# A change to a kernel

A Trainium2 kernel in Tile for eight cores. Each change is traced through the code before it is run; then its result is given, and at the end why.

## The inputs

From the reference program:

~~~python
kernel_name = 'mk_prb_d1_jaxref_r8_db2e30'
~~~

The reference program's inputs, by name, type and shape, before any split over the cores:

~~~text
L0_attn_x: bfloat16 [32, 256, 128]
L0_attn_ln1_g: bfloat16 [128]
L0_attn_ln1_b: bfloat16 [128]
L0_attn_ln2_g: bfloat16 [128]
L0_attn_ln2_b: bfloat16 [128]
L0_attn_rms_in_w: bfloat16 [128]
L0_attn_Wq: bfloat16 [128, 128]
L0_attn_Wk: bfloat16 [128, 128]
L0_attn_Wv: bfloat16 [128, 256]
L0_attn_conv_q_w: bfloat16 [128, 4]
L0_attn_conv_k_w: bfloat16 [128, 4]
L0_attn_conv_v_w: bfloat16 [256, 4]
L0_attn_Wa: bfloat16 [128, 4]
L0_attn_dt_bias: bfloat16 [4]
L0_attn_A_log: bfloat16 [4]
L0_attn_Wb: bfloat16 [128, 4]
L0_attn_Wg: bfloat16 [128, 256]
L0_attn_o_norm_w: bfloat16 [64]
L0_attn_Wo: bfloat16 [256, 128]
L0_attn_W2: bfloat16 [128, 128]
L0_attn_b2: bfloat16 [128]
L0_ffn_shared_up: bfloat16 [2, 64, 128]
L0_ffn_shared_down: bfloat16 [2, 128, 64]
L0_ffn_routed_up: bfloat16 [16, 64, 128]
L0_ffn_routed_down: bfloat16 [16, 128, 64]
L0_ffn_router_w: bfloat16 [16, 128]
~~~

## The kernel

This version passes the check below.

~~~python
import numpy as np
import ml_dtypes
import concourse.bass as bass
import concourse.tile as tile
from concourse import mybir
from concourse.kernels.custom_comms.mesh import tile_mesh_allgather_device
BF = mybir.dt.bfloat16
F32 = mybir.dt.float32
I32 = mybir.dt.int32
ALU = mybir.AluOpType
ACT = mybir.ActivationFunctionType
AX = mybir.AxisListType
PSUM = bass.MemoryType.PSUM
DRAM = bass.MemoryType.DRAM
LEVELS = (1, 2, 4, 8, 16, 32)
def input_shard_spec():
    return {"L0_attn_x": (("core_a", "core_b", "hbm"), None, None)}
def _consts():
    p = np.arange(128)
    q = np.arange(128)
    parts = {}
    parts["ident"] = np.eye(128)
    same = (p[:, None] // 64) == (q[None, :] // 64)
    parts["msj"] = same & (p[:, None] > q[None, :])
    parts["mcum"] = same & (p[:, None] <= q[None, :])
    i64 = np.arange(64)
    parts["mle"] = (p[:, None] % 64) <= i64[None, :]
    parts["neg"] = np.where(same & (q[None, :] >= p[:, None]), 0.0, -30000.0)
    parts["i64"] = (p[:, None] % 64) == i64[None, :]
    parts["i32"] = (p[:, None] % 32) == np.arange(32)[None, :]
    parts["chunk"] = (p[:, None] // 64) == np.arange(2)[None, :]
    lv = []
    for m in LEVELS:
        blk = np.arange(32) // m
        i = p % 64
        ok = ((i[:, None] // (2 * m)) == blk[None, :]) & ((i[:, None] % (2 * m)) >= m)
        diag = i[:, None] == (blk * 2 * m + np.arange(32) % m)[None, :]
        lv.append(np.where(ok, -1.0, 0.0) + diag)
    parts["lmask"] = np.concatenate(lv, 1)
    offs, cols, o = {}, [], 0
    for k, v in parts.items():
        offs[k] = (o, v.shape[1])
        cols.append(v.astype(np.float64))
        o += v.shape[1]
    return np.concatenate(cols, 1).astype(ml_dtypes.bfloat16), offs
def kernel(tc, ins, outs):
    import contextlib
    nc = tc.nc
    V, S, G, T, SY = nc.vector, nc.scalar, nc.gpsimd, nc.tensor, nc.sync
    carr, coff = _consts()
    cdram = nc.inline_tensor(carr, name="own_consts")
    low = np.tile((15 - np.arange(16)).astype(np.int32)[None, :], (128, 1))
    ldram = nc.inline_tensor(low, name="own_low")
    edram = nc.inline_tensor(np.tile(np.eye(128), (1, 8)).astype(ml_dtypes.bfloat16), name="own_eye")
    I = {k[3:]: v for k, v in ins.items()}
    NT = 8
    HV = (0, 1)
    es = contextlib.ExitStack()
    with es:
        cp = es.enter_context(tc.tile_pool(name="cp", bufs=1))
        dr = es.enter_context(tc.tile_pool(name="dr", bufs=1, space=DRAM))
        pp = [es.enter_context(tc.tile_pool(name="pp%d" % f, bufs=2, space=PSUM)) for f in HV]
        px = [es.enter_context(tc.tile_pool(name="px%d" % f, bufs=1, space=PSUM)) for f in HV]
        pf = es.enter_context(tc.tile_pool(name="pf", bufs=2, space=PSUM))
        def sb(shape, dt=BF, name=None, tag=None):
            return cp.tile(shape, dt, name=name, tag=tag or name)
        def two(shape, dt=BF, name=None):
            return [sb(shape, dt, name=name + str(f)) for f in HV]
        def dps(f, dt=F32, n=512):
            return pp[f].tile([128, n], dt, name="dps%d" % f, tag="dps%d" % f)
        def xps(f):
            return px[f].tile([128, 512], F32, name="xps%d" % f, tag="xps%d" % f)
        def fps(dt=F32, n=512):
            return pf.tile([128, n], dt, name="fps", tag="fps")
        def rsqrt(v, y, tmp, out=None):
            V.tensor_scalar(y.bitcast(I32), v.bitcast(I32), 1, None, ALU.logical_shift_right)
            V.tensor_scalar(y.bitcast(I32), y.bitcast(I32), -1.0, float(0x5F3759DF), ALU.mult, ALU.add)
            for it in range(2):
                V.tensor_tensor(tmp, y, y, ALU.mult)
                V.scalar_tensor_tensor(tmp, tmp, -0.5, v, ALU.mult, ALU.mult)
                V.scalar_tensor_tensor(y if out is None or it == 0 else out, tmp, 1.5, y, ALU.add, ALU.mult)
        x = two([128, 4, 128], name="x")
        xin = I["attn_x"][:, :, :].flatten_outer_dims().rearrange("(n p) d -> p n d", p=128)
        for f in HV:
            SY.dma_start(out=x[f][:], in_=xin[:, 4 * f:4 * f + 4, :])
        cst = sb([128, carr.shape[1]], name="cst")
        S.dma_start(out=cst[:], in_=cdram[:, :])
        C = {k: cst[:, o:o + n] for k, (o, n) in coff.items()}
        ident = C["ident"]
        def row_bcast(src, n, name, eng, dt=BF):
            t = sb([128, n], dt, name=name)
            eng.dma_start(out=t[:], in_=src[:].unsqueeze(0).to_broadcast([128, n]))
            return t
        g4 = sb([128, 4, 128], name="g4")
        SY.dma_start(out=g4[:], in_=I["attn_ln1_g"][:].unsqueeze(0).unsqueeze(0).to_broadcast([128, 4, 128]))
        b4 = sb([128, 4, 128], name="b4")
        S.dma_start(out=b4[:], in_=I["attn_ln1_b"][:].unsqueeze(0).unsqueeze(0).to_broadcast([128, 4, 128]))
        wqkv = sb([128, 512], name="wqkv")
        cw = sb([128, 512, 4], name="cw")
        rmsw = sb([128, 1], name="rmsw")
        SY.dma_start(out=rmsw[:], in_=I["attn_rms_in_w"][:].unsqueeze(1))
        for nm, a, b in (("q", 0, 128), ("k", 128, 256), ("v", 256, 512)):
            SY.dma_start(out=wqkv[:, a:b], in_=I["attn_W" + nm][:, :])
            src = I["attn_conv_%s_w" % nm][:, :].rearrange("c k -> (c k)")
            S.dma_start(out=cw[:, a:b, :].rearrange("p c k -> p (c k)"),
                        in_=src.unsqueeze(0).to_broadcast([128, (b - a) * 4]))
        wgab = sb([128, 264], name="wgab")
        SY.dma_start(out=wgab[:, 256:260], in_=I["attn_Wa"][:, :])
        SY.dma_start(out=wgab[:, 260:264], in_=I["attn_Wb"][:, :])
        dtb = row_bcast(I["attn_dt_bias"], 4, "dtb", SY)
        alog = row_bcast(I["attn_A_log"], 4, "alog", SY)
        SY.dma_start(out=wgab[:, 0:256], in_=I["attn_Wg"][:, :])
        rw = sb([16, 128], name="rw")
        SY.dma_start(out=rw[:], in_=I["ffn_router_w"][:, :])
        lowc = sb([128, 16], I32, name="lowc")
        SY.dma_start(out=lowc[:], in_=ldram[:, :])
        upn = sb([128, 9, 128], name="upn")
        SY.dma_start(out=upn[:, 0, :], in_=I["ffn_shared_up"][:, :, :].rearrange("s e h -> (s e) h"))
        SY.dma_start(out=upn[:, 1:9, :], in_=I["ffn_routed_up"][:, :, :].rearrange("(a b) e h -> (b e) a h", b=2))
        dnn = sb([128, 18, 64], name="dnn")
        SY.dma_start(out=dnn[:, 0:2, :], in_=I["ffn_shared_down"][:, :, :].rearrange("s h e -> h s e"))
        SY.dma_start(out=dnn[:, 2:18, :], in_=I["ffn_routed_down"][:, :, :].rearrange("s h e -> h s e"))
        wo = sb([128, 2, 128], name="wo")
        SY.dma_start(out=wo[:], in_=I["attn_Wo"][:, :].rearrange("(a p) d -> p a d", p=128))
        w2 = sb([128, 128], name="w2")
        SY.dma_start(out=w2[:], in_=I["attn_W2"][:, :])
        onw = sb([128, 1], name="onw")
        SY.dma_start(out=onw[0:64, :], in_=I["attn_o_norm_w"][:].unsqueeze(1))
        SY.dma_start(out=onw[64:128, :], in_=I["attn_o_norm_w"][:].unsqueeze(1))
        g2 = sb([128, 1], name="g2")
        SY.dma_start(out=g2[:], in_=I["attn_ln2_g"][:].unsqueeze(1))
        lb2 = sb([128, 1], name="lb2")
        SY.dma_start(out=lb2[:], in_=I["attn_ln2_b"][:].unsqueeze(1))
        b2 = sb([1, 128], name="b2")
        SY.dma_start(out=b2[:], in_=I["attn_b2"][:].unsqueeze(0))
        zero = sb([128, 512], name="zero")
        V.memset(zero[:].bitcast(F32), 0.0)
        warm = fps()
        for _ in range(36):
            T.matmul(warm[:], zero[:, 0:128], zero[:], start=True, stop=True)
        hT = two([128, 2, 259], name="hT")
        for f in HV:
            G.memset(hT[f][:, :, 0:3], 0.0)
        ones = sb([1, 128], name="ones")
        G.memset(ones[:], 1.0)
        dtb8 = sb([128, 8], F32, name="dtb8")
        G.memset(dtb8[:], 0.0)
        TT = [two([128, 2, 4, 128], name="TT%d_" % h) for h in range(4)]
        XB = [[two([128, 4, 128], name="X%d_%d_" % (k, h)) for h in range(4)] for k in range(2)]
        eye4 = edram[:, 0:512].rearrange("p (a i) -> p a i", a=4)
        for k in range(3):
            for f in HV:
                for h in range(4):
                    SY.dma_start(out=TT[h][f][:, 0] if k == 0 else XB[k - 1][h][f][:], in_=eye4)
        rms32 = sb([128, 1], F32, name="rms32")
        G.tensor_copy(rms32[:], rmsw[:])
        wtap = sb([128, 4, 512], name="wtap")
        for i in range(4):
            G.tensor_tensor(wtap[:, i, :], wqkv[:], cw[:, :, i], ALU.mult)
        G.tensor_copy(dtb8[:, 0:4], dtb[:])
        G.tensor_scalar(wgab[:, 260:264], wgab[:, 260:264], -1.0, None, ALU.mult)
        al = sb([128, 4], F32, name="al")
        xn = two([128, 4, 128], name="xn")
        xnT = two([128, 4, 128], name="xnT")
        qkv = two([128, 4, 512], name="qkv")
        gs = two([128, 2, 512], name="gs")
        g_all = sb([128, 8, 4], name="g_bf")
        g_bf = [g_all[:, 0:4, :], g_all[:, 4:8, :]]
        sb_all = sb([128, 8, 4], F32, name="sbeta")
        sbeta = [sb_all[:, 0:4, :], sb_all[:, 4:8, :]]
        eG = two([128, 40], F32, name="eG")
        last = [None, None, None, None]
        def htile(n, off=3):
            c = (n % 2) * 128 + off
            return hT[n // 4][:, (n % 4) // 2, c:c + 128]
        def norms(f):
            st = sb([128, 4, 6], F32, name="st%d" % f)
            mv = sb([128, 4, 2], F32, name="mv%d" % f)
            for n in range(4):
                V.bn_stats(out=st[:, n, :], in_=x[f][:, n, :])
            for n in range(4):
                V.bn_aggr(out=mv[:, n, :], in_=st[:, n, :])
            va = sb([128, 2, 4], F32, name="va%d" % f)
            s12 = sb([128, 2, 4], F32, name="s12%d" % f)
            ta = sb([128, 2, 4], F32, name="ta%d" % f)
            V.tensor_scalar(va[:, 0, :], mv[:, :, 1], 1e-5, None, ALU.add)
            V.tensor_scalar(va[:, 1, :], mv[:, :, 1], 1.0 + 1e-5, 1e-10, ALU.mult, ALU.add)
            rsqrt(va[:], s12[:], ta[:])
            h0 = sb([128, 4, 128], name="u%d" % f)
            h1 = sb([128, 4, 128], name="h1%d" % f)
            hsq = sb([128, 128], name="hsq%d" % f)
            rr = sb([128, 4], F32, name="rr%d" % f)
            for n in range(4):
                V.tensor_scalar(h0[:, n, :], x[f][:, n, :], mv[:, n, 0:1], s12[:, 1, n:n + 1], ALU.subtract, ALU.mult)
            V.tensor_tensor(h0[:], h0[:], g4[:], ALU.mult)
            V.tensor_tensor(h1[:], h0[:], b4[:], ALU.add)
            for n in range(4):
                S.activation(hsq[:], h1[:, n, :], ACT.Square, accum_out=rr[:, n:n + 1])
            V.tensor_scalar(rr[:], rr[:], 1.0 / 128, 1e-6, ALU.mult, ALU.add)
            r = sb([128, 4], F32, name="r%d" % f)
            tb_ = sb([128, 4], F32, name="tb%d" % f)
            rsqrt(rr[:], r[:], tb_[:])
            ps = dps(f, BF, 512)
            for n in range(4):
                h1_last = V.tensor_scalar(h1[:, n, :], h1[:, n, :], r[:, n:n + 1], None, ALU.mult)
                T.transpose(ps[:, n * 128:(n + 1) * 128], h1[:, n, :], ident)
            S.activation(hT[f][:, :, 3:259], ps[:].rearrange("p (b t) -> p b t", b=2), ACT.Copy, scale=rms32[:])
            if f == 1:
                S.activation(al[:], alog[:], ACT.Exp)
            nm = sb([128, 4], F32, name="nm%d" % f)
            V.scalar_tensor_tensor(nm[:], mv[:, :, 0], -1.0, s12[:, 0, :], ALU.mult, ALU.mult)
            return nm, s12, h1_last
        def xnorm(f, nm, s12):
            for n in range(4):
                S.activation(xn[f][:, n, :], x[f][:, n, :], ACT.Identity, bias=nm[:, n:n + 1], scale=s12[:, 0, n:n + 1])
            ps = fps(BF, 512)
            for n in range(4):
                T.transpose(ps[:, n * 128:(n + 1) * 128], xn[f][:, n, :], ident)
            S.activation(xnT[f][:].rearrange("p n t -> p (n t)"), ps[:], ACT.Copy)
        D = [two([128, 512], name="D%d_" % h) for h in range(4)]
        ab = xps(0)
        zs = {k: sb([128, 8, 8], F32, name="z_" + k) for k in ("z", "a", "w", "y", "e", "d")}
        def gates():
            z, za, w1, y0, ey, dn = (zs[k] for k in ("z", "a", "w", "y", "e", "d"))
            for n in range(8):
                T.matmul(ab[:, n * 8:(n + 1) * 8], htile(n), wgab[:, 256:264], start=True, stop=True)
            V.tensor_tensor(z[:], ab[:, 0:64].rearrange("p (n k) -> p n k", n=8), dtb8[:].unsqueeze(1).to_broadcast([128, 8, 8]), ALU.add)
            V.scalar_tensor_tensor(za[:], z[:], -1.0, z[:], ALU.mult, ALU.max)
            S.activation(za[:], za[:], ACT.Exp, scale=-1.0)
            V.tensor_scalar(w1[:], za[:], 2.0, None, ALU.add)
            V.reciprocal(w1[:], w1[:])
            V.scalar_tensor_tensor(y0[:], za[:], 2.0, w1[:], ALU.mult, ALU.mult)
            e = S.activation(ey[:], y0[:], ACT.Exp)
            V.scalar_tensor_tensor(dn[:], za[:], 1.0, ey[:], ALU.add, ALU.add)
            V.scalar_tensor_tensor(ey[:], za[:], 1.0, ey[:], ALU.add, ALU.subtract)
            V.reciprocal(dn[:], dn[:])
            V.scalar_tensor_tensor(ey[:], ey[:], 2.0, dn[:], ALU.mult, ALU.mult)
            V.scalar_tensor_tensor(ey[:], za[:], 0.02, ey[:], ALU.is_ge, ALU.mult)
            V.tensor_tensor(y0[:], y0[:], ey[:], ALU.add)
            V.scalar_tensor_tensor(z[:], z[:], 0.0, y0[:], ALU.max, ALU.add)
            V.scalar_tensor_tensor(g_all[:], z[:, :, 0:4], -1.0, al[:].unsqueeze(1).to_broadcast([128, 8, 4]), ALU.mult, ALU.mult)
            return e
        def decay(f):
            gflat = g_bf[f].rearrange("p n h -> p (n h)")
            cg = dps(f)
            T.matmul(cg[:, 0:16], C["mcum"], gflat, start=True, stop=True)
            T.matmul(cg[:, 16:32], C["msj"], gflat, start=True, stop=True)
            S.activation(eG[f][:, 0:32], cg[:, 0:32], ACT.Exp)
            rhsD = [sb([128, 4, 64], name="rhsD%d_%d" % (h, f)) for h in range(4)]
            for h in range(4):
                (G if h % 2 else V).tensor_tensor(
                    rhsD[h][:], C["mle"].unsqueeze(1).to_broadcast([128, 4, 64]),
                    g_bf[f][:, :, h:h + 1].to_broadcast([128, 4, 64]), ALU.mult)
            for h in range(4):
                ps = dps(f)
                T.matmul(ps[:], C["msj"], rhsD[h][:].unsqueeze(2).to_broadcast([128, 4, 2, 64]), start=True, stop=False)
                T.matmul(ps[:], ident, C["neg"].unsqueeze(1).to_broadcast([128, 4, 128]), start=False, stop=True)
                S.activation(D[h][f][:], ps[:], ACT.Exp)
        ediag = two([128, 8, 32], F32, name="ediag")
        def chunk_decay(f):
            gflat = g_bf[f].rearrange("p n h -> p (n h)")
            gexp = sb([128, 16, 32], name="gexp%d" % f)
            G.tensor_copy(gexp[:], gflat.unsqueeze(2).to_broadcast([128, 16, 32]))
            cg = dps(f)
            for n in range(4):
                T.matmul(cg[:, 2 * n:2 + 2 * n], gexp[:, 4 * n:4 * n + 4, :].rearrange("p h k -> p (h k)"), C["chunk"], start=True, stop=True)
            last[f] = S.activation(eG[f][:, 32:40], cg[:, 0:8], ACT.Exp)
            G.tensor_tensor(ediag[f][:], eG[f][:, 32:40].unsqueeze(2).to_broadcast([128, 8, 32]),
                            C["i32"].unsqueeze(1).to_broadcast([128, 8, 32]), ALU.mult)
        def silu2(dst, ps):
            last[3] = S.activation(dst, ps[:], ACT.Silu)
        def project(f):
            for n in range(4):
                ps = dps(f)
                for i in range(4):
                    T.matmul(ps[:], htile(4 * f + n, i), wtap[:, i, :], start=(i == 0), stop=(i == 3))
                silu2(qkv[f][:, n, :], ps)
        def gate_proj(f):
            for a in range(2):
                ps = fps()
                T.matmul(ps[:], wgab[:, a * 128:(a + 1) * 128], hT[f][:, :, 3:259], start=True, stop=True)
                silu2(gs[f][:, a, :], ps)
        kn = two([128, 4, 128], name="kn")
        qn = two([128, 4, 128], name="qn")
        qg = two([128, 4, 128], name="qg")
        kT = two([128, 4, 128], name="kT")
        qT_ = two([128, 4, 128], name="qT_")
        R = two([128, 4, 4, 96], name="R")
        PK = two([128, 4, 4, 192], name="PK")
        Lb = [two([128, 4, 128], name="Lb%d_" % h) for h in range(4)]
        def l2(f):
            qsq = sb([128, 4, 256], name="qsq%d" % f, tag="sq%d" % f)
            V.tensor_tensor(qsq[:], qkv[f][:, :, 0:256], qkv[f][:, :, 0:256], ALU.mult)
            ss = sb([128, 4, 8], F32, name="ss%d" % f)
            V.tensor_reduce(ss[:], qsq[:].rearrange("p n (h d) -> p n h d", d=32), axis=AX.X, op=ALU.add)
            V.tensor_scalar(ss[:], ss[:], 1e-6, None, ALU.add)
            rs = sb([128, 4, 8], F32, name="rs%d" % f)
            tr = sb([128, 4, 8], F32, name="tr%d" % f)
            rsqrt(ss[:], rs[:], tr[:])
            cq = sb([128, 4, 4], F32, name="cq%d" % f)
            V.tensor_scalar(cq[:], rs[:, :, 0:4], 32.0 ** -0.5, None, ALU.mult)
            return cq, rs
        def hv(t, a):
            return t[:, :, a:a + 128].rearrange("p n (h d) -> p n h d", d=32)
        def hb(c, d=32):
            return c.unsqueeze(3).to_broadcast([128, 4, 4, d])
        def scale(f, cq, rs):
            eGi = eG[f][:, 0:16].rearrange("p (n h) -> p n h", n=4)
            eGd = eG[f][:, 16:32].rearrange("p (n h) -> p n h", n=4)
            ck = sb([128, 4, 4], F32, name="ck%d" % f)
            V.tensor_tensor(ck[:], rs[:, :, 4:8], sbeta[f], ALU.mult)
            kn_last = V.tensor_tensor(hv(kn[f], 0), hv(qkv[f], 128), hb(ck[:]), ALU.mult)
            ps = dps(f, BF, 512)
            for n in range(4):
                T.transpose(ps[:, n * 128:(n + 1) * 128], kn[f][:, n, :], ident)
            S.activation(kT[f][:].rearrange("p n t -> p (n t)"), ps[:], ACT.Copy)
            ckd = sb([128, 4, 4], F32, name="ckd%d" % f)
            V.tensor_tensor(ckd[:], ck[:], eGd, ALU.mult)
            ckd2 = sb([128, 2, 4, 4], F32, name="ckd2%d" % f)
            V.tensor_tensor(ckd2[:].rearrange("p c n h -> p c (n h)"),
                            ckd[:].rearrange("p n h -> p (n h)").unsqueeze(1).to_broadcast([128, 2, 16]),
                            C["chunk"].unsqueeze(2).to_broadcast([128, 2, 16]), ALU.mult)
            ckg = sb([128, 4, 4], F32, name="ckg%d" % f)
            V.scalar_tensor_tensor(ckg[:], ck[:], -1.0, eGi, ALU.mult, ALU.mult)
            cqg = sb([128, 4, 4], F32, name="cqg%d" % f)
            V.tensor_tensor(cqg[:], cq[:], eGi, ALU.mult)
            G.tensor_tensor(hv(qn[f], 0), hv(qkv[f], 0), hb(cq[:]), ALU.mult)
            G.tensor_tensor(R[f][:, :, :, 0:32].rearrange("p h n d -> p n h d"), hv(qkv[f], 128), hb(ckg[:]), ALU.mult)
            G.tensor_tensor(R[f][:, :, :, 32:96].rearrange("p h n d -> p n h d"),
                            qkv[f][:, :, 256:512].rearrange("p n (h d) -> p n h d", d=64), hb(sbeta[f], 64), ALU.mult)
            G.tensor_tensor(hv(qg[f], 0), hv(qkv[f], 0), hb(cqg[:]), ALU.mult)
            for c in range(2):
                G.tensor_tensor(PK[f][:, :, :, 128 + 32 * c:160 + 32 * c].rearrange("p h n d -> p n h d"),
                                hv(qkv[f], 128), hb(ckd2[:, c]), ALU.mult)
            return kn_last
        def q_transpose(f):
            ps = dps(f, BF, 512)
            for n in range(4):
                T.transpose(ps[:, n * 128:(n + 1) * 128], qn[f][:, n, :], ident)
            S.activation(qT_[f][:].rearrange("p n t -> p (n t)"), ps[:], ACT.Copy)
        def kq(f, h, which):
            r = slice(32 * h, 32 * h + 32)
            ps = dps(f)
            for n in range(4):
                T.matmul(ps[:, n * 128:(n + 1) * 128], kT[f][r, n, :], (qT_ if which else kT)[f][r, n, :],
                         start=(n == 0), stop=True, skip_group_check=True, tile_position=(32 * h, 0))
            dst = PK[f][:, h, :, 0:128] if which else Lb[h][f][:]
            V.tensor_tensor(dst, ps[:].rearrange("p (n i) -> p n i", n=4),
                            D[h][f][:].rearrange("p (n i) -> p n i", n=4), ALU.mult)
            if not which:
                G.affine_select(out=dst, in_=dst, pattern=[[0, 4], [-1, 128]], compare_op=ALU.not_equal, fill=1.0, base=0, channel_multiplier=1)
        gB = sb([128, 8, 1024], name="gB")
        def router():
            ps = fps()
            rps = fps(BF, 1024)
            T.transpose(rps[:, 0:16], rw[:], ident[0:16, 0:16])
            rwT = sb([128, 16], name="rwT")
            V.tensor_copy(rwT[:], rps[:, 0:16])
            for n in range(NT):
                T.matmul(ps[:, n * 16:(n + 1) * 16], xnT[n // 4][:, n % 4, :], rwT[:], start=True, stop=True)
            lg = ps[:, 0:128].rearrange("p (n r) -> p n r", n=NT)
            mx = sb([128, NT], F32, name="mx")
            V.tensor_reduce(mx[:], lg, axis=AX.X, op=ALU.max)
            ee = sb([128, NT, 16], F32, name="ee")
            V.tensor_tensor(ee[:], lg, mx[:].unsqueeze(2).to_broadcast([128, NT, 16]), ALU.subtract)
            last[2] = S.activation(ee[:], ee[:], ACT.Exp)
            es_ = sb([128, NT], F32, name="es")
            V.tensor_reduce(es_[:], ee[:], axis=AX.X, op=ALU.add)
            V.reciprocal(es_[:], es_[:])
            eu = sb([128, NT, 16], F32, name="eu")
            V.tensor_scalar(eu[:].bitcast(I32), ee[:].bitcast(I32), -16, None, ALU.bitwise_and)
            V.tensor_tensor(eu[:].bitcast(I32), eu[:].bitcast(I32), lowc[:].unsqueeze(1).to_broadcast([128, NT, 16]), ALU.bitwise_or)
            m8 = sb([128, NT, 8], F32, name="m8")
            for n in range(NT):
                V.max(m8[:, n, :], eu[:, n, :])
            V.tensor_tensor(eu[:], eu[:], m8[:, :, 3:4].to_broadcast([128, NT, 16]), ALU.is_ge)
            V.tensor_tensor(ee[:], ee[:], eu[:], ALU.mult)
            gt = sb([128, NT, 16], name="gt")
            V.tensor_tensor(gt[:], ee[:], es_[:].unsqueeze(2).to_broadcast([128, NT, 16]), ALU.mult)
            gps = fps(BF, 1024)
            for n in range(NT):
                T.transpose(gps[0:16, n * 128:(n + 1) * 128], gt[:, n, :], ident)
            gT = sb([16, 1024], name="gT")
            V.tensor_copy(gT[:], gps[0:16, :])
            gdr = dr.tile([16, 1024], BF, name="gdr")
            SY.dma_start(out=gdr[:], in_=gT[:])
            gview = gdr[:].rearrange("(a b) t -> b a t", b=2)
            for e in range(2):
                SY.dma_start(out=gB[e * 64:(e + 1) * 64, :, :],
                             in_=gview[e].unsqueeze(0).to_broadcast([64, 8, 1024]))
        def cols(t, m, second):
            v = t.rearrange("p n (b s j) -> p (n b) s j", s=2, j=m)
            return v[:, :, 1 if second else 0, :]
        def level(lv, f, h, xp):
            m = LEVELS[lv]
            nb = 32 // m
            lm = C["lmask"][:, lv * 32:(lv + 1) * 32].rearrange("p (b j) -> p b j", j=m)
            end = m == 32
            tt = TT[h][f]
            X = tt[:, 0] if lv == 0 else XB[lv % 2][h][f][:]
            ps = xp[:, (h % 2) * 256:(h % 2) * 256 + 256]
            for n in range(4):
                src = ident.unsqueeze(1) if lv == 0 else tt[:, 0, n:n + 1, :]
                T.matmul(ps[:, n * 64:(n + 1) * 64], Lb[h][f][:, n, :], cols(src, m, False),
                         start=True, stop=True, skip_group_check=True)
            yield
            xf = cols(X, m, False)
            V.tensor_tensor(xf.rearrange("p (g b) j -> p g b j", b=nb),
                            ps.rearrange("p (g b j) -> p g b j", b=nb, j=m),
                            lm.unsqueeze(1).to_broadcast([128, 8, nb, m]), ALU.mult)
            if lv == 0:
                ps = dps(f, BF, 512)
                for n in range(4):
                    T.transpose(ps[:, n * 128:(n + 1) * 128], X[:, n, :], ident)
                S.activation(tt[:, 1].rearrange("p n i -> p (n i)"), ps[:], ACT.Copy)
                return
            ps = dps(f)
            for n in range(4):
                if not end:
                    T.matmul(ps[:, n * 64:(n + 1) * 64], tt[:, 1, n, :], cols(X[:, n:n + 1, :], m, False),
                             start=True, stop=True, skip_group_check=True)
                T.matmul(ps[:, 256 + n * 64:256 + (n + 1) * 64], X[:, n, :], cols(tt[:, 1, n:n + 1, :], m, True),
                         start=True, stop=True, skip_group_check=True)
            if end:
                S.activation(cols(tt[:, 1], m, True), ps[:, 256:512].rearrange("p (n j) -> p n j", j=m), ACT.Copy)
            else:
                base = tt[:].rearrange("p a n i -> p (a n i)")
                sel = bass.AP(base.tensor, base.offset, [list(base.ap[0]), [512 + m, 2], [2 * m, 8 * nb], [1, m]])
                S.activation(sel, ps[:].rearrange("p (a n j) -> p a n j", a=2, j=m), ACT.Copy)
            if 1 <= lv < 4:
                G.tensor_copy(xf.rearrange("p (g b) j -> p g b j", b=2 * nb),
                              cols(ident.unsqueeze(1), m, False).unsqueeze(1).to_broadcast([128, 4, 2 * nb, m]))
        def levels():
            for lv in range(6):
                for u in range(2):
                    for f in HV:
                        xp = xps(f)
                        run(level(lv, f, 2 * u, xp), level(lv, f, 2 * u + 1, xp))
                for f in HV:
                    if lv == 1:
                        q_transpose(f)
                    if lv in (2, 3):
                        for h in (2 * lv - 4, 2 * lv - 3):
                            kq(f, h, 1)
        Z = [sb([128, 4, 512], name="Z%d" % f, tag="qkv%d" % f)[:].rearrange("p a b -> p (a b)")[:, 0:1536].rearrange("p (h n d) -> p h n d", h=4, n=4) for f in HV]
        qT = two([128, 4, 128], name="qT")
        AT = two([128, 4, 2, 32], name="AT")
        Sb = two([128, 2, 3, 64], name="Sb")
        og = two([128, 2, 4, 128], name="og")
        osq = [sb([128, 2, 4, 128], name="osq%d" % f, tag="sq%d" % f) for f in HV]
        x1 = two([128, 4, 128], F32, name="x1")
        every_ = {}
        def back(f, n0, K):
            nt, tl = slice(n0, n0 + K), "%d_%d" % (f, n0)
            ns = range(n0, n0 + K)
            nb = K // 2
            hs = 4 // K
            for h0 in range(0, 4, hs):
                ps = dps(f)
                for h in range(h0, h0 + hs):
                    for n in ns:
                        o = ((h - h0) * K + n - n0) * 96
                        T.matmul(ps[:, o:o + 96], TT[h][f][:, 1, n, :], R[f][:, h, n, :],
                                 start=(o == 0), stop=True, skip_group_check=True)
                S.activation(Z[f][:, h0:h0 + hs, nt, :].rearrange("p h n d -> p h (n d)"),
                             ps[:, 0:384].rearrange("p (h d) -> p h d", h=hs), ACT.Copy)
            yield
            pB = xps(f)
            first = True
            for c, cn in ((0, ns), (1, ns[::2])):
                for k, n in enumerate(cn):
                    o = c * 64 * K + k * 64
                    for h in range(4):
                        T.matmul(pB[32 * h:32 * h + 32, o:o + 64], PK[f][:, h, n, 128 + 32 * c:160 + 32 * c], Z[f][:, h, n, 32:96],
                                 start=first, stop=True, skip_group_check=True, tile_position=(0, 32 * h))
                    first = False
            for m0 in range(n0, n0 + K, 2):
                ps = dps(f)
                for k in range(2):
                    n = m0 + k
                    T.matmul(ps[:, k * 192:k * 192 + 128], qg[f][:, n, :], ident, start=(k == 0), stop=False, skip_group_check=True)
                    for h in range(4):
                        T.matmul(ps[32 * h:32 * h + 32, k * 192:(k + 1) * 192], Z[f][:, h, n, 0:32], PK[f][:, h, n, :],
                                 start=False, stop=True, skip_group_check=True, tile_position=(0, 32 * h))
                pv = ps[:, 0:384].rearrange("p (n d) -> p n d", d=192)
                V.tensor_tensor(AT[f][:, m0:m0 + 2].rearrange("p n c d -> p n (c d)"), pv[:, :, 128:192],
                                ediag[f][:, 2 * m0:2 * m0 + 4, :].rearrange("p (n c) d -> p n (c d)", c=2), ALU.add)
                S.activation(qT[f][:, m0:m0 + 2, :], pv[:, :, 0:128], ACT.Copy)
            yield
            b0 = n0 // 2
            bs = slice(b0, b0 + nb)
            B0 = pB[:, 0:64 * K].rearrange("p (b s v) -> p b s v", s=2, v=64)
            B1 = pB[:, 64 * K:64 * K + 64 * nb].rearrange("p (b v) -> p b v", v=64)
            V.tensor_copy(Sb[f][:, bs, 0, :], B0[:, :, 0, :])
            for j, dst in ((1, B1), (2, B0[:, :, 1, :])):
                for b in range(nb):
                    for h in range(4):
                        r = slice(32 * h, 32 * h + 32)
                        n = n0 + 2 * b
                        a = AT[f][r, n, 1, :] if j == 1 else AT[f][r, n + 1, 0, :]
                        T.matmul(dst[r, b, :], a, Sb[f][r, b0 + b, j - 1, :], start=False, stop=True,
                                 skip_group_check=True, tile_position=(32 * h, 32 * h))
                V.tensor_copy(Sb[f][:, bs, j, :], dst)
                yield
            for hh in range(2):
                ps = dps(f)
                for k in range(2):
                    h = 2 * hh + k
                    for n in ns:
                        o = (n - n0) * 128
                        T.matmul(ps[64 * k:64 * k + 64, o:o + 128], Z[f][:, h, n, 32:96], PK[f][:, h, n, 0:128],
                                 start=(n == n0), stop=False, skip_group_check=True, tile_position=(0, 64 * k))
                for j in (1, 2, 3):
                    for b in range(nb):
                        for k in range(2):
                            h = 2 * hh + k
                            r = slice(32 * h, 32 * h + 32)
                            n, c = n0 + 2 * b + j // 2, j % 2
                            o = (n - n0) * 128 + c * 64
                            T.matmul(ps[64 * k:64 * k + 64, o:o + 64], Sb[f][r, b0 + b, j - 1, :],
                                     qT[f][r, n, c * 64:c * 64 + 64], start=False, stop=True, skip_group_check=True,
                                     tile_position=(32 * h, 64 * k))
                S.activation(osq[f][:, hh, nt, :].rearrange("p n t -> p (n t)"), ps[:, 0:128 * K], ACT.Square)
                V.tensor_tensor(og[f][:, hh, nt, :].rearrange("p n t -> p (n t)"), ps[:, 0:128 * K], gs[f][:, hh, 128 * n0:128 * (n0 + K)], ALU.mult)
            yield
            ps = dps(f)
            for n in ns:
                for hh in range(2):
                    o = (n - n0) * 4 + hh * 2
                    T.matmul(ps[:, o:o + 2], osq[f][:, hh, n, :], C["chunk"], start=True, stop=True)
            so = sb([128, 4 * K], F32, name="so" + tl)
            V.tensor_scalar(so[:], ps[:, 0:4 * K], 1.0 / 64, 1e-6, ALU.mult, ALU.add)
            ro = sb([128, 4 * K], F32, name="ro" + tl)
            rt = sb([128, 4 * K], F32, name="rt" + tl)
            rob = sb([128, 4 * K], name="rob" + tl)
            rsqrt(so[:], ro[:], rt[:], rob[:])
            yield
            for hh in range(2):
                ps = dps(f)
                for n in ns:
                    for k in range(2):
                        o = (n - n0) * 4 + hh * 2 + k
                        T.matmul(ps[64 * k:64 * k + 64, (n - n0) * 128:(n - n0 + 1) * 128],
                                 rob[:, o:o + 1].to_broadcast([128, 64]), ident, start=True, stop=True)
                ogv = og[f][:, hh, nt, :].rearrange("p n t -> p (n t)")
                V.tensor_tensor(ogv, ogv, ps[:, 0:128 * K], ALU.mult)
            yield
            xv = x1[f]
            W = 128 * K
            ps = dps(f)
            for n in ns:
                for hh in range(2):
                    o = (n - n0) * 128
                    T.matmul(ps[:, o:o + 128], og[f][:, hh, n, :], wo[:, hh, :], start=(hh == 0), stop=(hh == 1))
            V.tensor_tensor(xv[:, nt, :], ps[:, 0:W].rearrange("p (n d) -> p n d", n=K), xn[f][:, nt, :], ALU.add)
            st2 = sb([128, K, 6], F32, name="st2" + tl)
            mv2 = sb([128, K, 2], F32, name="mv2" + tl)
            for n in range(K):
                V.bn_stats(out=st2[:, n, :], in_=xv[:, n0 + n, :])
            for n in range(K):
                V.bn_aggr(out=mv2[:, n, :], in_=st2[:, n, :])
            yield
            v2 = sb([128, K], F32, name="v2" + tl)
            V.tensor_scalar(v2[:], mv2[:, :, 1], 1e-5, None, ALU.add)
            r2 = sb([128, K], F32, name="r2" + tl)
            t2 = sb([128, K], F32, name="t2" + tl)
            rsqrt(v2[:], r2[:], t2[:])
            yield
            h2 = sb([128, K, 128], name="h2" + tl)
            ps = dps(f, BF, 512)
            for n in range(K):
                V.tensor_scalar(h2[:, n, :], xv[:, n0 + n, :], mv2[:, n, 0:1], r2[:, n:n + 1], ALU.subtract, ALU.mult)
                T.transpose(ps[:, n * 128:(n + 1) * 128], h2[:, n, :], ident)
            h2T = sb([128, W], name="h2T" + tl)
            S.activation(h2T[:], ps[:, 0:W], ACT.Identity, bias=lb232[:], scale=g232[:])
            xvf = xv[:, nt, :].rearrange("p n d -> p (n d)")
            G.tensor_tensor(xvf, xvf, xs[f][:, 128 * n0:128 * n0 + W], ALU.add)
            ge = sb([128, W], name="ge" + tl)
            ps = dps(f)
            T.matmul(ps[:, 0:W], ones[:], b2[:].unsqueeze(1).to_broadcast([1, K, 128]), start=True, stop=False, skip_group_check=True)
            for n in range(K):
                T.matmul(ps[:, n * 128:(n + 1) * 128], h2T[:, n * 128:(n + 1) * 128], w2[:], start=False, stop=True, skip_group_check=True)
            with tc.issue_after(last[1].ins), tc.issue_after(last[2].ins):
                S.activation(ge[:], ps[:, 0:W], ACT.Gelu)
            mine = sb([128, W], name="mine" + tl)
            V.tensor_tensor(mine[:], ge[:], xvf, ALU.add)
            if f not in every_:
                every_[f] = sb([128, 9, 512], name="every%d" % f, tag="big%d" % f)
            every = every_[f][:].rearrange("p a b -> p (a b)")[:, 1024 * n0:1024 * n0 + 8 * W].rearrange("p (r w) -> p r w", r=8)
            tile_mesh_allgather_device(tc, every, mine[:], "R p f -> S p R f", replica_groups=[list(range(8))])
            for r in range(8):
                (SY if r % 2 == 0 else S).dma_start(out=ov[r][:, 4 * f + n0:4 * f + n0 + K, :], in_=every[:, r, :].rearrange("p (n d) -> p n d", n=K))
        ov = outs[0][:, :, :].flatten_outer_dims().rearrange("(r n p) d -> r p n d", r=8, p=128)
        upT = sb([128, 9, 128], name="upT")
        dnT = sb([128, 9, 128], name="dnT")
        onw32 = sb([128, 1], F32, name="onw32")
        g232 = sb([128, 1], F32, name="g232")
        lb232 = sb([128, 1], F32, name="lb232")
        act = [sb([128, 9, 512], name="act%d" % f, tag="big%d" % f) for f in HV]
        xs = two([128, 512], name="xs")
        def ffn_weights():
            dv = dnn[:].rearrange("p (a b) e -> p a (b e)", b=2)
            for src, dst in ((upn[:], upT), (dv, dnT)):
                for a0, a1 in ((0, 5), (5, 9)):
                    ps = fps(BF, 1024)
                    for a in range(a0, a1):
                        T.transpose(ps[:, (a - a0) * 128:(a - a0 + 1) * 128], src[:, a, :], ident)
                    S.activation(dst[:, a0:a1, :].rearrange("p a d -> p (a d)"), ps[:, 0:(a1 - a0) * 128], ACT.Copy)
            G.tensor_copy(onw32[:], onw[:])
            G.tensor_scalar(wo[:].rearrange("p a d -> p (a d)"), wo[:].rearrange("p a d -> p (a d)"), onw32[:], None, ALU.mult)
            G.tensor_copy(g232[:], g2[:])
            G.tensor_copy(lb232[:], lb2[:])
        def ffn(f):
            with tc.issue_after(last[1].ins), tc.issue_after(last[2].ins):
                for a in range(9):
                    ps = fps()
                    T.matmul(ps[:], upT[:, a, :], xnT[f][:].rearrange("p n t -> p (n t)"), start=True, stop=True)
                    S.activation(act[f][:, a, :], ps[:], ACT.Gelu)
                    if a > 0:
                        G.tensor_tensor(act[f][:, a, :], act[f][:, a, :], gB[:, a - 1, f * 512:(f + 1) * 512], ALU.mult)
            ps = fps()
            for n in range(4):
                for a in range(9):
                    T.matmul(ps[:, n * 128:(n + 1) * 128], act[f][:, a, n * 128:(n + 1) * 128], dnT[:, a, :], start=(a == 0), stop=(a == 8))
            V.tensor_tensor(xs[f][:], ps[:], x[f][:].rearrange("p n d -> p (n d)"), ALU.add)
        def run(*gens):
            gens = list(gens)
            while gens:
                for g in list(gens):
                    try:
                        next(g)
                    except StopIteration:
                        gens.remove(g)
        nm0, s0, _ = norms(0)
        nm1, s1, _ = norms(1)
        ey_exp = gates()
        with tc.issue_after(ey_exp.ins):
            for f in HV:
                project(f)
            for f in HV:
                gate_proj(f)
        with tc.issue_after(last[3].ins):
            S.activation(sb_all[:], zs["z"][:, :, 4:8], ACT.Exp, scale=-0.5)
            nr = []
            for f in HV:
                nr.append(l2(f))
            for f in HV:
                decay(f)
                scale(f, *nr[f])
                for h in range(4):
                    kq(f, h, 0)
            for f in HV:
                chunk_decay(f)
        xnorm(0, nm0, s0)
        xnorm(1, nm1, s1)
        with tc.issue_after(last[3].ins):
            router()
        levels()
        ffn_weights()
        ffn(0)
        ffn(1)
        run(back(0, 0, 2), back(0, 2, 2), back(1, 0, 2), back(1, 2, 2))
~~~

## The check

Each version is built for the chip and then run in the instruction-level simulator with its race detector on. The run must end, and the outputs must be finite and agree with the reference within bounds. A version can fail by a data race, a semaphore race, a deadlock, NaN or inf, wrong values, a read of memory that it has not written, or a refusal by the build. The simulator fills memory that was never written with NaN and refuses most reads of bytes that still belong to an earlier tile. Tile gives a tile its slot at its first write; tiles of one tag take their slots in the order in which the code first writes them, while other ready work may be reordered; a deadlock over slots is found when the kernel is built.

## Change 1, to the kernel above

~~~diff
--- before.py
+++ after.py
@@ -169,7 +169,7 @@
         sb_all = sb([128, 8, 4], F32, name="sbeta")
         sbeta = [sb_all[:, 0:4, :], sb_all[:, 4:8, :]]
         eG = two([128, 40], F32, name="eG")
-        last = [None, None, None, None]
+        last = [None] * 6
         def htile(n, off=3):
             c = (n % 2) * 128 + off
             return hT[n // 4][:, (n % 4) // 2, c:c + 128]
@@ -324,6 +324,8 @@
             V.scalar_tensor_tensor(ckg[:], ck[:], -1.0, eGi, ALU.mult, ALU.mult)
             cqg = sb([128, 4, 4], F32, name="cqg%d" % f)
             V.tensor_tensor(cqg[:], cq[:], eGi, ALU.mult)
+            return cqg, ckd2, ckg
+        def pool_copies(f, cq, cqg, ckd2, ckg):
             G.tensor_tensor(hv(qn[f], 0), hv(qkv[f], 0), hb(cq[:]), ALU.mult)
             G.tensor_tensor(R[f][:, :, :, 0:32].rearrange("p h n d -> p n h d"), hv(qkv[f], 128), hb(ckg[:]), ALU.mult)
             G.tensor_tensor(R[f][:, :, :, 32:96].rearrange("p h n d -> p n h d"),
@@ -332,7 +334,6 @@
             for c in range(2):
                 G.tensor_tensor(PK[f][:, :, :, 128 + 32 * c:160 + 32 * c].rearrange("p h n d -> p n h d"),
                                 hv(qkv[f], 128), hb(ckd2[:, c]), ALU.mult)
-            return kn_last
         def q_transpose(f):
             ps = dps(f, BF, 512)
             for n in range(4):
@@ -348,7 +349,7 @@
             V.tensor_tensor(dst, ps[:].rearrange("p (n i) -> p n i", n=4),
                             D[h][f][:].rearrange("p (n i) -> p n i", n=4), ALU.mult)
             if not which:
-                G.affine_select(out=dst, in_=dst, pattern=[[0, 4], [-1, 128]], compare_op=ALU.not_equal, fill=1.0, base=0, channel_multiplier=1)
+                last[4 + f] = G.affine_select(out=dst, in_=dst, pattern=[[0, 4], [-1, 128]], compare_op=ALU.not_equal, fill=1.0, base=0, channel_multiplier=1)
         gB = sb([128, 8, 1024], name="gB")
         def router():
             ps = fps()
@@ -430,18 +431,16 @@
             if 1 <= lv < 4:
                 G.tensor_copy(xf.rearrange("p (g b) j -> p g b j", b=2 * nb),
                               cols(ident.unsqueeze(1), m, False).unsqueeze(1).to_broadcast([128, 4, 2 * nb, m]))
-        def levels():
+        def levels(f):
             for lv in range(6):
                 for u in range(2):
-                    for f in HV:
-                        xp = xps(f)
-                        run(level(lv, f, 2 * u, xp), level(lv, f, 2 * u + 1, xp))
-                for f in HV:
-                    if lv == 1:
-                        q_transpose(f)
-                    if lv in (2, 3):
-                        for h in (2 * lv - 4, 2 * lv - 3):
-                            kq(f, h, 1)
+                    xp = xps(f)
+                    run(level(lv, f, 2 * u, xp), level(lv, f, 2 * u + 1, xp))
+                if lv == 1:
+                    q_transpose(f)
+                if lv in (2, 3):
+                    for h in (2 * lv - 4, 2 * lv - 3):
+                        kq(f, h, 1)
         Z = [sb([128, 4, 512], name="Z%d" % f, tag="qkv%d" % f)[:].rearrange("p a b -> p (a b)")[:, 0:1536].rearrange("p (h n d) -> p h n d", h=4, n=4) for f in HV]
         qT = two([128, 4, 128], name="qT")
         AT = two([128, 4, 2, 32], name="AT")
@@ -566,10 +565,12 @@
             t2 = sb([128, K], F32, name="t2" + tl)
             rsqrt(v2[:], r2[:], t2[:])
             yield
+            nm2 = sb([128, K], F32, name="nm2" + tl)
+            V.scalar_tensor_tensor(nm2[:], mv2[:, :, 0], -1.0, r2[:], ALU.mult, ALU.mult)
             h2 = sb([128, K, 128], name="h2" + tl)
             ps = dps(f, BF, 512)
             for n in range(K):
-                V.tensor_scalar(h2[:, n, :], xv[:, n0 + n, :], mv2[:, n, 0:1], r2[:, n:n + 1], ALU.subtract, ALU.mult)
+                S.activation(h2[:, n, :], xv[:, n0 + n, :], ACT.Identity, bias=nm2[:, n:n + 1], scale=r2[:, n:n + 1])
                 T.transpose(ps[:, n * 128:(n + 1) * 128], h2[:, n, :], ident)
             h2T = sb([128, W], name="h2T" + tl)
             S.activation(h2T[:], ps[:, 0:W], ACT.Identity, bias=lb232[:], scale=g232[:])
@@ -641,22 +642,29 @@
                 gate_proj(f)
         with tc.issue_after(last[3].ins):
             S.activation(sb_all[:], zs["z"][:, :, 4:8], ACT.Exp, scale=-0.5)
-            nr = []
+            nr, sc = [], []
             for f in HV:
                 nr.append(l2(f))
             for f in HV:
                 decay(f)
-                scale(f, *nr[f])
+                sc.append(scale(f, *nr[f]))
                 for h in range(4):
                     kq(f, h, 0)
+        levels(0)
+        with tc.issue_after(last[3].ins):
             for f in HV:
-                chunk_decay(f)
+                with tc.issue_after(last[4 + f].ins):
+                    pool_copies(f, nr[f][0], *sc[f])
+            with tc.issue_after(last[5].ins):
+                for f in HV:
+                    chunk_decay(f)
         xnorm(0, nm0, s0)
         xnorm(1, nm1, s1)
         with tc.issue_after(last[3].ins):
             router()
-        levels()
         ffn_weights()
         ffn(0)
+        run(back(0, 0, 2), back(0, 2, 2))
+        levels(1)
         ffn(1)
-        run(back(0, 0, 2), back(0, 2, 2), back(1, 0, 2), back(1, 2, 2))
+        run(back(1, 0, 2), back(1, 2, 2))
~~~

### Trace

1. The diff, hunk by hunk.
 - `last` grows from 4 to 6 entries.
 - `scale` now stops after `cqg` and returns `cqg, ckd2, ckg`. The Pool products move to a new `pool_copies(f, cq, cqg, ckd2, ckg)`, which writes `qn`, `R`, `qg` and the two 32-column tails of `PK`. `return kn_last` goes.
 - `kq` stores its `affine_select` in `last[4 + f]`.
 - `levels` takes `f` and drops both loops over `HV`. Among others, it touches `xps(f)`, `TT`, `XB`, `Lb`, `qT_` and `PK[..., 0:128]`.
 - `back` adds `nm2` and computes `h2` on the Scalar engine.
 - The driver calls `levels(0)` before the `pool_copies` and `chunk_decay` calls, runs `back(0, ...)` before `levels(1)`, and calls `ffn(1)` after `levels(1)`.

2. `last`. The indices in use are 1 (`chunk_decay`), 2 (`router`), 3 (`silu2`), and 4 and 5 (`kq` with which=0). The four calls `kq(f, h, 0)` for each f run in the driver before `levels(0)`, so `last[4]` and `last[5]` hold the h=3 `affine_select` of each half when `.ins` is taken. The entry is not overwritten later, since `kq(f, h, 1)` skips that branch. In `back`, `last[1].ins` needs `chunk_decay(1)` and `last[2].ins` needs `router()`; both come earlier in the driver. No `None` is dereferenced.

3. `scale` split, arguments. `nr[f]` is `(cq, rs)` and `sc[f]` is `(cqg, ckd2, ckg)`, so `pool_copies(f, nr[f][0], *sc[f])` matches the signature. The scalars have one buffer each, with the names carrying f, so holding them longer costs no slot. `kn_last` was not used by the old driver either: it called `scale(f, *nr[f])` and dropped the value. This hunk is consistent in itself.

4. Pool operands in `pool_copies`. All of them are SBUF tiles: `qkv`, `cq`, `ckg`, `sbeta`, `cqg`, `ckd2`. The Trainium skill, page "PSUM — Partial Sum Buffer", bars Pool from PSUM; none of these is in PSUM. Legal.

5. `levels(0)`, trip lv=0, f=0. For u=0 and u=1, `xp = xps(0)`, and `level` reads `Lb[h][0]`, written by `kq(0, h, 0)`, and `ident`. It writes into `TT[h][0][:, 0]`, which was filled earlier by the `eye4` DMA, and into `TT[h][0][:, 1]` through the transposes. All sources exist at this point. The tile `ab = xps(0)` has the same tag, and its last reader is in `gates()`, much earlier. Nothing is missing at lv=0.

6. Trip lv=1, f=0. The two `run(level(1, ...))` calls read `tt[:, 0]`, `tt[:, 1]` and `XB[1][h][0]`, all present. Then the line `if lv == 1: q_transpose(f)` runs with f=0. Its body is `T.transpose(ps[:, n * 128:(n + 1) * 128], qn[f][:, n, :], ident)` for n=0..3, followed by a copy into `qT_[0]`. Question: who has written `qn[0]` by now?

7. Writers of `qn`. The name occurs in three roles: the allocation `qn = two([128, 4, 128], name="qn")`, the read in `q_transpose`, and the single write `G.tensor_tensor(hv(qn[f], 0), hv(qkv[f], 0), hb(cq[:]), ALU.mult)`. Before the change that write stood in `scale`, which ran before `levels()`. After it, the write stands only in `pool_copies`, and the driver's order is `scale(0)`, `kq(0, ...)`, `scale(1)`, `kq(1, ...)`, `levels(0)`, and only then `pool_copies(0, ...)`. So at the time `q_transpose(0)` is traced, no instruction has written any byte of `qn[0]`.

8. Could the scheduler's reordering put the write first? Dependencies are taken in the order in which the instructions are traced. The transposes come first and the Pool write after, so the pair gives a write-after-read edge, which keeps the write behind the read. The `issue_after(last[4].ins)` around `pool_copies(0)` only delays the Pool writes behind the h=3 `affine_select`; it orders nothing ahead of the transposes. The tile also receives its slot at its first write, which is that later write. The transposes therefore read a tile with no slot, or bytes nobody wrote, on every schedule. This does not close.

9. Reach of the fault. At lv=2, `kq(0, 0, 1)` and `kq(0, 1, 1)`, and at lv=3 `kq(0, 2, 1)` and `kq(0, 3, 1)`, use `qT_[0]` and fill `PK[0][:, h, :, 0:128]`. All of half 0's intra-chunk query products rest on the unwritten tile. `levels(1)` runs after `pool_copies(1)`, so `qn[1]` is written before `q_transpose(1)`; half 1 is sound here.

10. Remaining reads of moved data. `R[0]`, `qg[0]` and the `PK[0]` tails are first read in `back(0, ...)`, after `pool_copies(0)`. `ediag[0]` comes from `chunk_decay(0)`, also before `back`. `Z[0]` shares tag `qkv0`, and its first write in `back(0)` follows the last `qkv[0]` reads in `pool_copies(0)`. Tag `big0` goes `act[0]` then `every_[0]`, with `ffn(0)` before `back(0)`; tag `big1` likewise. These close.

11. `back`'s new normalisation. `nm2 = -mean * r2`, and the activation gives `x*r2 - mean*r2`, the same value as (x - mean)*r2. The Trainium skill, page "ScalarE: Activation LUTs", gives `out = func(scale * in + bias)` with per-partition pointer operands; `nm2[:, n:n + 1]` and `r2[:, n:n + 1]` are [128,1] F32. The index n runs over 0 and 1 with K=2, inside [128, 2]. `nm2` grows each of the four calls by 8 bytes of data per partition. Closes.

12. Weighing. The only fault found is the read of `qn[0]` by the four transposes at lv=1 of `levels(0)`, ahead of its only write. It depends on no timing. Were it run through, NaN would be what the transposes pick up, but the unwritten read itself comes first. The forecast is a failure by reading memory never written.

Verdict before the run: it reads memory that it has not written, or goes out of bounds (chance of passing: 3 in 100).

### Result

The version produced NaN or inf.

~~~text
concourse.bass_interp.WorkerFailure: Worker process crashed during simulation: 1 (exit code 1), 2 (exit code 1), 3 (exit code 1), 4 (exit code 1), 5 (exit code 1), 6 (exit code 1), 7 (exit code 1), 8 (exit code 1)
Worker 1 raised bass_rust.NonfiniteError: dps0_858 has 65536 nan elements, 100%
(The other workers' errors are in this exception's `raised`, and on stderr.)
~~~

## Trying a fix

Steps 6 to 8 found it: `q_transpose(0)` reads `qn[0]` before its only write. `dps0` is half 0's tag, and the transposes' 128 x 512 output gives 65536 elements, 100% NaN. That write must precede `levels(0)`; returning it to `scale` leaves the other products deferred.

~~~diff
--- before.py
+++ after.py
@@ -325,7 +325,7 @@
             cqg = sb([128, 4, 4], F32, name="cqg%d" % f)
             V.tensor_tensor(cqg[:], cq[:], eGi, ALU.mult)
+            G.tensor_tensor(hv(qn[f], 0), hv(qkv[f], 0), hb(cq[:]), ALU.mult)
             return cqg, ckd2, ckg
-        def pool_copies(f, cq, cqg, ckd2, ckg):
-            G.tensor_tensor(hv(qn[f], 0), hv(qkv[f], 0), hb(cq[:]), ALU.mult)
+        def pool_copies(f, cqg, ckd2, ckg):
             G.tensor_tensor(R[f][:, :, :, 0:32].rearrange("p h n d -> p n h d"), hv(qkv[f], 128), hb(ckg[:]), ALU.mult)
             G.tensor_tensor(R[f][:, :, :, 32:96].rearrange("p h n d -> p n h d"),
@@ -655,5 +655,5 @@
             for f in HV:
                 with tc.issue_after(last[4 + f].ins):
-                    pool_copies(f, nr[f][0], *sc[f])
+                    pool_copies(f, *sc[f])
             with tc.issue_after(last[5].ins):
                 for f in HV:
~~~

The `qn` product now precedes both transposes in code, so they wait for it. `R`, `qg`, the `PK` tails and `ediag` are first read in `back`, after their writes. No tile or byte is added. The remaining risk is a fault hidden so far in the new order of halves, such as a slot deadlock over `dps0`, `xps0` or `fps`, or in the collectives with `levels(1)` between them. Each half keeps its former tile order, which favours passing. Chance of passing: 87 in 100.

The patched version passed the check.

The run confirms that the order is mended and that the halved `levels` and the later `chunk_decay` pass with it; no hunk was tested alone, and the patched version was not run on a chip. Two sentences before that run need correction. The write need not precede all of `levels(0)`, only `q_transpose(0)` in its trip lv=1. Half 0 also does not keep its whole former tile order: the `dps0` tile of `chunk_decay(0)` now comes after those of `levels(0)`. The patch cures the fault. It gives up one part of the change: the `qn` product no longer waits behind `last[4 + f]`. By the code, moving the `pool_copies` loop alone ahead of `levels(0)` would mend it too and keep that order, but it would no longer place the other products after `levels(0)`; this was not run.

## Why change 1 failed

The rule is that a value must be written before it is read; the changed code breaks it, and the stated NaN fill makes the run show it. Before the change `scale` wrote `qn`, and the driver called `scale` for both halves before `levels()`.

On a chip (not run) this does harm: the transposes take whatever bytes lie in `qn[0]`, the proper values arrive too late, and `PK[0][:, h, :, 0:128]` carries the error through `back(0, ...)` to the outputs.

The trace in hindsight. The forecast of a failure was right; the form of the failure was not. Step 7 decided it, by finding the single writer of `qn` and its place after `levels(0)`.

Step 12 is false in "the unwritten read itself comes first": the run reported NaN. The build also let the early read through, so of step 8's alternatives, "a tile with no slot, or bytes nobody wrote", the second is what the run fits. Step 2's list of indices leaves out `last[0]`, which `chunk_decay(0)` sets and nothing reads; its conclusion stands.

The patched version keeps `pool_copies` for the other products, `last[4 + f]`, the split `levels` and the `nm2` activation, and it passes, which agrees with steps 2, 4, 10 and 11. The trace named no second fault, and the run showed none.

To carry over. When writes are moved out of a helper into a later call, list every reader of each moved buffer, including those in nested conditional calls such as `if lv == 1: q_transpose(f)`, and check that the new call is traced before the first of them.
